# A change to a kernel

A Trainium2 kernel in raw Bass. Each change is traced through the code before it is run; then its result is given, and at the end why.

## The inputs

From the reference program:

~~~python
kernel_name = 'mk_adaln_ffn_d2_seqx_r8_3f1e5d'
~~~

The reference program's inputs, by name, type and shape:

~~~text
x: float32 [64, 32, 512]
itok_B_78_3631: int32 [64]
itok_B_2_6: int32 [64]
L0_cond_log_dt: float32 [32]
L0_cond_C: float32 [32, 64, 2]
L0_cond_log_A_real: float32 [32, 64]
L0_cond_A_imag: float32 [32, 64]
L0_cond_D: float32 [32]
L0_ffn_w1: float32 [1792, 512]
L0_ffn_w1_scale: float32 [14, 4]
L0_ffn_w3: float32 [1792, 512]
L0_ffn_w3_scale: float32 [14, 4]
L0_ffn_w2: float32 [512, 1792]
L0_ffn_w2_scale: float32 [4, 14]
L1_cond_W_gate: float32 [1376, 512]
L1_cond_W_up: float32 [1376, 512]
L1_cond_W_down: float32 [512, 1376]
L1_cond_A_gate: float32 [1, 16, 16, 512]
L1_cond_B_gate: float32 [1, 16, 1376, 16]
L1_cond_A_up: float32 [1, 16, 16, 512]
L1_cond_B_up: float32 [1, 16, 1376, 16]
L1_cond_A_down: float32 [1, 16, 16, 1376]
L1_cond_B_down: float32 [1, 16, 512, 16]
L1_ffn_W: float32 [512, 512]
L1_ffn_b: float32 [512]
~~~

## The kernel

This version passes the check below. Parts that the changes do not touch are left out, as marked.

~~~python
from contextlib import ExitStack
import numpy as np
import concourse.bass as bass
from concourse import mybir
F32 = mybir.dt.float32
F32R = mybir.dt.float32r
BF16 = mybir.dt.bfloat16
I32 = mybir.dt.int32
ALU = mybir.AluOpType
ACT = mybir.ActivationFunctionType
AX = mybir.AxisListType
P = 128
BATCH, HEADS, L = 64, 32, 512
TOK = BATCH * HEADS
KB = L // P
NT = 4
TT = TOK // NT
HPT = HEADS // NT
# ... lines 19 to 27 left out
GT = GB * HEADS
NSTATE = 64
NA, NB = 16, 32
KROW = L + P
YD, GD = 3, 4
ON_VECTOR = (3, 7, 11, 13, 15)
MAGIC = float(3 << 22)
LN2_HI, LN2_LO = 0.693359375, -2.12194440e-4
# ... lines 36 to 41 stand in the diff
    shape[dim] = n
    return ap.to_broadcast(shape)
def build(nc, x_t, par, d_row, length, idx, w0, sc0, w1, tab_a, tab_l, tab_bd, wq, bias, rowbase, out):
    with ExitStack() as top:
        scope = [top]
        def sb(name, shape, dt=F32):
            return scope[0].enter_context(nc.sbuf_tensor(name, shape, dt))
        def sem(name):
            return top.enter_context(nc.semaphore(name))
        krev = [nc.dram_tensor(n, (HEADS, KROW), F32, kind="Internal").ap() for n in ("krev_hi", "krev_lo")]
        ps_gu = [top.enter_context(nc.psum_tensor(f"ps_gu{i}", [P, 512], F32))[:] for i in range(3)]
        ps_d = top.enter_context(nc.psum_tensor("ps_d", [P, 4, 512], F32))
        ps_t = top.enter_context(nc.psum_tensor("ps_t", [P, 512], F32))
# ... lines 55 to 67 left out
        a_hi = sb("a_hi", [P, KB, TOK], F32R)
# ... lines 69 to 75 left out
        dn_hi = sb("dn_hi", [P, 2, L], F32R)
        dn_lo = sb("dn_lo", [P, 2, L], F32R)
        raw = sb("raw", [P, 2, 3, L])
        with ExitStack() as state_space:
            scope[0] = state_space
            par_sb = sb("par_sb", [P, 4, HEADS])
            e3 = sb("e3", [P, 3, HEADS])
            sm = [sb(f"sm{i}", [P, HEADS]) for i in range(8)]
            nri = sb("nri", [P, 2, HEADS])
# ... lines 85 to 91 stand in the diff
        scope[0] = top
        s_act = sb("s_act", [P, 2, TT])
        h_hi = sb("h_hi", [P, 2, TT], F32R)
        h_lo = sb("h_lo", [P, 2, TT], F32R)
# ... lines 96 to 107 left out
        s_chain = sem("s_chain")
# ... lines 109 to 111 left out
            if not (isinstance(n, int) and n == 0):
                eng.wait_ge(s, n)
        def mm3(pe, out_ap, st_hi, st_lo, mv_hi, mv_lo, start, stop, skip=False):
            pe.matmul(out_ap, st_hi, mv_hi, start=start, stop=False, skip_group_check=skip)
# ... lines 116 to 121 stand in the diff
        s_sc0, s_xh, s_xl = sem("s_sc0"), sem("s_xh"), sem("s_xl")
        s_grid, s_sin, s_theta, s_trig, s_sf, s_kp, s_kh, s_kl, s_kz = (sem(n) for n in (
            "s_grid", "s_sin", "s_theta", "s_trig", "s_sf", "s_kp", "s_kh", "s_kl", "s_kz"))
        s_kw = [sem(f"s_kw{t}") for t in range(NT)]
        s_step, s_pw, s_mag, s_plink, s_den = (sem(n) for n in ("s_step", "s_pw", "s_mag", "s_plink", "s_den"))
        s_raw0, s_wsc, s_whg, s_wlg, s_whd, s_wld = ([sem(f"{n}{f}") for f in range(2)] for n in (
            "s_raw0_", "s_wsc", "s_whg", "s_wlg", "s_whd", "s_wld"))
        s_conv, s_cmul, s_yhi, s_ylo = sem("s_conv"), sem("s_cmul"), sem("s_yhi"), sem("s_ylo")
        s_g, s_u, s_silu, s_mul, s_hh, s_hl, s_d = ([sem(f"{n}{f}") for f in range(2)] for n in (
            "s_g", "s_u", "s_silu", "s_mul", "s_hh", "s_hl", "s_d"))
        s_ev, s_evk, s_x1h, s_x1l = sem("s_ev"), sem("s_evk"), sem("s_x1h"), sem("s_x1l")
        s_wall, s_wsum, v_zero = sem("s_wall"), sem("s_wsum"), sem("v_zero")
        c_a, c_tr, c_ah, c_al, c_tp, c_tm, c_th, c_tl = ([sem(f"{n}{i}") for i in range(2)] for n in (
            "c_a", "c_tr", "c_ah", "c_al", "c_tp", "c_tm", "c_th", "c_tl"))
        r_l, r_lt, r_turn = sem("r_l"), sem("r_lt"), sem("r_turn")
        r_bh, r_bl, r_bl0, r_adh, r_adl = sem("r_bh"), sem("r_bl"), sem("r_bl0"), sem("r_adh"), sem("r_adl")
        r_tdm, r_tdh, r_tdl = sem("r_tdm"), sem("r_tdh"), sem("r_tdl")
        r_bd, r_bdh, r_bdl, q_bd = sem("r_bd"), sem("r_bdh"), sem("r_bdl"), sem("q_bd")
        q_td, q_tev = sem("q_td"), sem("q_tev")
        e_b, e_cc, e_qm, e_wp, e_wm, e_wq, e_ss, e_am, e_rt, e_cl, e_qb, e_tp, e_qt = (sem(n) for n in (
            "e_b", "e_cc", "e_qm", "e_wp", "e_wm", "e_wq", "e_ss", "e_am", "e_rt", "e_cl", "e_qb", "e_tp", "e_qt"))
        e_w = [sem(f"e_w{i}") for i in range(2)]
        e_zf, e_xs, e_xt, e_y, e_yb, e_gb, e_op, e_od, e_out = (sem(n) for n in (
            "e_zf", "e_xs", "e_xt", "e_y", "e_yb", "e_gb", "e_op", "e_od", "e_out"))
        ss, am, ra, cc, dq = (sb(n, [P, NSUB]) for n in ("ss", "am", "ra", "cc", "dq"))
        with ExitStack() as layer0:
            scope[0] = layer0
            scale0 = sb("scale0", [P, NF0, 12])
            cmask = sb("cmask", [P, KB, BATCH])
            toep_hi = sb("toep_hi", [P, HPT, L], F32R)
            toep_lo = sb("toep_lo", [P, HPT, L], F32R)
            with ExitStack() as lengths:
                scope[0] = lengths
                len_i = sb("len_i", [P, BATCH], I32)
                len_f = sb("len_f", [P, BATCH])
                pos = sb("pos", [P, KB, BATCH])
# ... lines 158 to 163 stand in the diff
            pow2 = sb("pow2", [P, 9])
            lgrid = sb("lgrid", [P, 64])
            shift = sb("shift", [P, 64])
            dm = sb("dm", [1, 2, HPT, NB])
            onehot = sb("onehot", [1, NA])
            zero = sb("zero", [HEADS, P])
            k_hi = sb("k_hi", [NA, 2, HPT, NB], F32R)
            k_lo = sb("k_lo", [NA, 2, HPT, NB], F32R)
            with ExitStack() as tables:
                scope[0] = tables
                theta = sb("theta", [P, HPT, 64])
                trig = sb("trig", [P, 2, HPT, 64])
# ... lines 176 to 184 left out
        pk = ps_d[0:NA, :, 0:HPT * NB].rearrange("a t (h b) -> a t h b", b=NB)
        a_hi4, a_lo4, acc4 = by_head(a_hi), by_head(a_lo), by_head(acc)
        x1b4 = x1b[:].rearrange("p k (b h) -> p k h b", h=HEADS)
        conv_bank = (ps_t[:], ps_gu[2])
# ... lines 189 to 240 left out
            return lr_raw[:, :, f * 2 * P:(f + 1) * 2 * P]
        def gather(pool, dst, table, group):
            return pool.indirect_dma_start(out=dst, out_offset=None, in_=table,
                                           in_offset=bass.IndirectOffsetOnAxis(ap=group, axis=0))
# ... lines 245 to 253 stand in the diff
                sp.dma_start(scale0[:].rearrange("p f c -> p (f c)"),
                             bass.AP(tensor=sc0.tensor, offset=0, ap=[[0, P], [1, NF0 * 12]])).then_inc(s_sc0, 16)
                for f in range(2):
                    sp.dma_start(raw[:, f].rearrange("p a n -> p (a n)"), w0[f]).then_inc(s_raw0[f], 16)
                sp.wait_ge(s_grid, 1)
                for i in range(2):
                    sp.dma_start(krev[i][:, L:KROW], zero[:]).then_inc(s_kz, 16)
# ... lines 261 to 280 stand in the diff
                for t in range(2, NT):
                    sp.dma_start(x_tile(acc, t), x_tile(x_t, t)).then_inc(s_x[t], 16)
                def weights(c):
                    for f in range(2):
                        sp.wait_ge(s_wlg[f], c)
                        sp.wait_ge(s_wld[f], c)
                        sp.dma_start(raw[:, f].rearrange("p a n -> p (a n)"),
                                     w0[bass.ds(c * 2 + f, 1)].rearrange("a p n -> p (a n)")).then_inc(s_raw0[f], 16)
                weights(1)
                sp.dma_start(rowb[:], rowbase).then_inc(s_rb, 16)
                with nc.allow_non_contiguous_dma(reason="512 small integers"):
                    for b in range(GB):
                        sp.dma_start(ixr[b * RANK:(b + 1) * RANK, :],
                                     bass.AP(tensor=idx.tensor, offset=b, ap=[[0, RANK], [GB, NG]])).then_inc(s_ix, 16)
# ... lines 295 to 297 left out
                sp.wait_ge(s_sf, 3 * NT)
# ... lines 299 to 305 left out
                with sp.Fori(NC0, CL) as c:
                    for f in range(2):
                        sp.wait_ge(s_wlg[f], c + 1)
                        sp.wait_ge(s_wld[f], c + 1)
                        sp.dma_start(raw[:, f].rearrange("p a n -> p (a n)"),
                                     w1[bass.ds(c * 2 + (2 + f - 2 * NC0), 1)].rearrange("a p n -> p (a n)")).then_inc(s_raw0[f], 16)
# ... lines 312 to 319 left out
                sp.dma_start(bias_sb, bass.AP(tensor=bias.tensor, offset=0, ap=[[0, P], [1, L]])).then_inc(e_b, 16)
# ... lines 321 to 325 left out
            def _(pool):
# ... lines 327 to 330 left out
                pool.memset(shift[:], 0.0).then_inc(s_plink, 1)
                for k in range(9):
                    pool.memset(pow2[:, k:k + 1], float(1 << k))
                pool.memset(zero[:], 0.0).then_inc(s_grid, 1)
                pool.memset(dm[:], 0.0)
                pool.memset(onehot[:], 0.0).then_inc(s_grid, 1)
                pool_chain[0] += 1
                pool.wait_ge(s_plink, pool_chain[0])
                pool.memset(shift[:, 0:NA], 0.25)
                pool.memset(shift[0:64, 2 * NA:64], 0.25).then_inc(s_plink, 1)
                pool_chain[0] += 1
                pool.iota(pos[:], [[P, KB], [0, BATCH]], base=P - 1, channel_multiplier=-1,
                          allow_small_or_imprecise_dtypes=True).then_inc(s_grid, 1)
                def link(ins):
# ... lines 345 to 368 stand in the diff
                    if t >= 2:
                        pool.wait_ge(s_sf, 3 * (t - 1))
                    pool.memset(mg[:, :, NA - 1:NA], 1.0)
                    link(pool.memset(mg[:, :, NA + NB - 1:NA + NB], 1.0))
                    for e, first, doublings in ((NA + NB, 0, 5), (NA, 5, 4)):
                        for k in range(doublings):
                            n = 1 << k
# ... lines 376 to 392 stand in the diff
                lm = lmask[:].rearrange("p (b h) -> p b h", h=HEADS)
                pool.affine_select(out=lm, in_=lm, compare_op=ALU.is_ge, fill=0.0, base=0,
                                   pattern=[[-RANK, GB], [0, HEADS]], channel_multiplier=1).then_inc(s_grid, 1)
                pool.wait_ge(s_grid, 5)
                pool.affine_select(out=lm, in_=lm, compare_op=ALU.is_ge, fill=0.0, base=RANK - 1,
                                   pattern=[[RANK, GB], [0, HEADS]], channel_multiplier=-1).then_inc(s_grid, 1)
# ... lines 399 to 406 left out
                pool.tensor_scalar(ixr[:], ixr[:], float(RANK), 0.0, ALU.mult, ALU.add).then_inc(r_row, 1)
                pool.wait_ge(r_row, 1)
                pool.tensor_tensor(rows0[:], ixr[:], rowb[:], ALU.add).then_inc(r_row, 1)
                pool.tensor_tensor(rows[:], ixr[:], rowb[:], ALU.add).then_inc(r_row, 1)
# ... lines 411 to 431 left out
                with pool.Fori(NC0, CL) as c:
# ... lines 433 to 439 left out
                    pool.tensor_scalar(rows[:], rows[:], float(EXP * RANK), 0.0, ALU.add, ALU.add).then_inc(r_next, 1)
# ... lines 441 to 448 left out
                def x_sums(first, end):
                    for s in range(first, end):
# ... lines 451 to 455 left out
                        pool.tensor_tensor(x_sum[s % 3].rearrange("p (k n) -> p k n", k=KB), a_hi[:, :, sl].bitcast(F32),
                                           a_lo[:, :, sl].bitcast(F32), ALU.add).then_inc(e_xs, 1)
# ... lines 458 to 468 left out
                for s in range(NSUB):
# ... lines 470 to 473 left out
                    pool.tensor_tensor(z[:, s], z[:, s], gb[:, s % GD], ALU.add).then_inc(e_op, 1)
            @block.tensor
            def _(pe):
                def state_sums(t):
                    pe.wait_ge(s_sf, 3 * (t + 1))
                    pe.matmul(pk[:, t], onehot[:], dm[:, t % 2], start=True, stop=True)
                    for h in range(HPT):
# ... lines 481 to 491 stand in the diff
                        if q == 1 and t:
                            pe.wait_ge(s_silu[1], t)
                        for i in range(2):
                            hh = 2 * q + i
                            for d in range(KB):
                                lags = slice(L - P * (d + 1), L - P * d)
                                h = t * HPT + hh
                                last = mm3(pe, bank[:, i, d:KB, :], toep_hi[:, hh, lags], toep_lo[:, hh, lags],
                                           a_hi4[:, 0:KB - d, h, :], a_lo4[:, 0:KB - d, h, :],
                                           start=(d == 0), stop=True, skip=True)
                        last.then_inc(s_conv, 1)
                def chunk(c, first, last_chunk):
                    for t in range(NT):
                        m = c * NT + t
                        if first:
                            pe.wait_ge(s_ylo, 4 * (t + 1))
                        for f in range(2):
# ... lines 509 to 512 left out
                            for k in range(KB):
                                mv = (a_hi[:, k, t * TT:(t + 1) * TT], a_lo[:, k, t * TT:(t + 1) * TT])
                                last = mm3(pe, ps_gu[G_BANK[f]], gu_hi[:, f, 0, k], gu_lo[:, f, 0, k], *mv,
# ... lines 516 to 519 left out
                            elif not (first and t == 0):
                                pe.wait_ge(s_mul[0], m)
                            for k in range(KB):
                                mv = (a_hi[:, k, t * TT:(t + 1) * TT], a_lo[:, k, t * TT:(t + 1) * TT])
# ... lines 524 to 536 stand in the diff
                            if t == 0:
                                pe.wait_ge(s_wld[f], c + 1)
                            pe.wait_ge(s_hl[f], m + 1)
                            if f == 0 and not (first and t == 0):
# ... lines 541 to 545 left out
                def first_group(u):
# ... lines 547 to 551 left out
                        pe.wait_ge(s_silu[1], M1)
                    for j in range(2 * KB):
                        last = pe.transpose(first_bank[u][j // KB][:, (j % KB) * P:(j % KB + 1) * P],
                                            ar_raw[:, u, j * P:(j + 1) * P], ident_f[:])
# ... lines 556 to 562 stand in the diff
                    chunk(c, False, False)
                chunk(NC0 - 1, False, True)
                def transposes(u, n):
                    pe.wait_ge(c_a[u], n * 16 + 16)
# ... lines 567 to 570 left out
                def pair(i, last_pair):
                    for u in range(2):
                        first = isinstance(i, int) and i == 0
# ... lines 574 to 735 left out
                x_rows(3)
                products(3, 7)
                quantised(3)
                products(7, NSUB)
# ... lines 740 to 747 stand in the diff
                        act.wait_ge(s_sf, 3 * (t - 1))
                    act.activation(trig[:, t % 2], theta[:], ACT.Sin, scale=TWO_PI).then_inc(s_trig, 1)
                def x_high(t):
                    act.wait_ge(s_x[t], 16)
# ... lines 752 to 781 stand in the diff
                        for f in range(2):
                            act.wait_ge(s_g[f], m + 1)
                            if not (first and t == 0):
                                act.wait_ge(s_hl[f], m)
                            act.activation(s_act[:, f], ps_gu[G_BANK[f]], ACT.Silu).then_inc(s_silu[f], 1)
                            act.wait_ge(s_mul[f], m + 1)
                            if not (first and t == 0):
                                act.wait_ge(s_d[f], m)
                            act.activation(h_hi[:, f], s_act[:, f], ACT.Copy).then_inc(s_hh[f], 1)
                            if t == NT - 1:
                                if last_chunk:
                                    act.wait_ge(s_raw0[f], 16 * (NC0 + 1))
                                else:
                                    act.wait_ge(s_wsc[f], c + 2)
                                act.wait_ge(s_u[f], m + 1)
                                act.activation(gu_hi[:, f].rearrange("p a k n -> p (a k n)"),
                                               raw[:, f, 0:2].rearrange("p a n -> p (a n)"), ACT.Copy).then_inc(s_whg[f], 1)
                        if first and t == 0:
                            kernel_high(2)
                            kernel_high(3)
                        if first and t + 1 < NT:
                            conv_high(t + 1)
                        if first and t + 2 < NT:
                            x_high(t + 2)
                        if last_chunk and t == NT - 1:
                            for u in range(2):
                                act.wait_ge(c_tr[u], 1)
                                for w in range(2):
                                    ins = act.activation(ar_hi[:, u, w * KB:(w + 1) * KB].rearrange("p k n -> p (k n)"),
                                                         first_bank[u][w], ACT.Copy)
                                ins.then_inc(c_ah[u], 1)
                        if t == NT - 1:
                            for f in range(2):
                                act.wait_ge(s_d[f], m + 1)
                                act.activation(dn_hi[:, f], raw[:, f, 2], ACT.Copy).then_inc(s_whd[f], 1)
# ... lines 817 to 820 left out
                def x1_high(g):
                    act.activation(x_group(a_hi, g), x_group(x1b, g), ACT.Copy).then_inc(s_x1h, 1)
# ... lines 823 to 826 left out
                def split(u, n):
                    act.wait_ge(c_tr[u], n + 1)
                    past(act, c_tp[u], n)
                    act.activation(ar_hi[:, u].rearrange("p k n -> p (k n)"), a_bank[u], ACT.Copy).then_inc(c_ah[u], 1)
                def pair(i, last_pair):
                    for u in range(2):
                        first = isinstance(i, int) and i == 0
# ... lines 834 to 836 left out
                        act.activation(t_hi[:, :, bass.ds(i * (2 * GT) + u * GT, GT)],
                                       tm[:, u].rearrange("p (a n) -> p a n", a=2), ACT.Copy).then_inc(c_th[u], 1)
                        if not last_pair:
                            at = bass.ds(i * (2 * GT) + (2 + u) * GT, GT)
                            act.activation(a_hi[:, :, at], x1b[:, :, at], ACT.Copy).then_inc(s_x1h, 1)
# ... lines 842 to 845 left out
                def gate(f, m):
                    act.wait_ge(s_g[f], m + 1)
                    act.wait_ge(s_hl[f], m)
                    act.activation(s_act[:, f], ps_gu[G_BANK[f]], ACT.Silu).then_inc(s_silu[f], 1)
# ... lines 850 to 978 left out
            def _(dve):
                def link(ins):
                    chain[0] += 1
                    ins.then_inc(s_chain, 1)
                    dve.wait_ge(s_chain, chain[0])
                def ts(o, i, a, b, op0, op1=None):
                    link(dve.tensor_scalar(o, i, a, b, op0, op1) if op1 is not None
                         else dve.tensor_scalar(o, i, a, None, op0))
                def tt(o, i, j, op):
                    link(dve.tensor_tensor(o, i, j, op))
                def stt(o, i, s, j, op0, op1):
                    link(dve.scalar_tensor_tensor(out=o, in0=i, scalar=s, in1=j, op0=op0, op1=op1))
                def exp32(o, i, n):
                    xc, k, r, p = (t[:, 0:n] for t in tmp)
                    ki = kint[:, 0:n]
                    ts(xc, i, -87.0, 88.0, ALU.max, ALU.min)
                    ts(k, xc, LOG2E, MAGIC, ALU.mult, ALU.add)
                    ts(k, k, MAGIC, None, ALU.subtract)
                    stt(r, k, -LN2_HI, xc, ALU.mult, ALU.add)
                    stt(r, k, -LN2_LO, r, ALU.mult, ALU.add)
                    ts(p, r, 1.0 / 5040, None, ALU.mult)
                    for c in (1.0 / 720, 1.0 / 120, 1.0 / 24, 1.0 / 6, 0.5, 1.0):
# ... lines 1001 to 1017 stand in the diff
                scale_1 = kint[:, 0:HEADS].bitcast(F32)
                tt(t0, tmp[3][:, 0:HEADS], scale_1, ALU.mult)
                stt(em, scale_1, -1.0, t0, ALU.add, ALU.add)
                dve.wait_ge(s_den, 1)
                link(dve.reciprocal(den, den))
                dve.wait_ge(s_sin, 2)
                sn, sh = trig_small[0], trig_small[1]
                stt(t0, sh, 2.0, sh, ALU.mult, ALU.mult)
# ... lines 1026 to 1038 left out
                def state_tables(t):
                    hs = slice(t * HPT, (t + 1) * HPT)
                    tg, mg, st, fm = trig[:, t % 2], mag[:, t % 2], S[:, t % 2], Fm[:, t % 2]
                    dve.wait_ge(s_trig, t + 1)
                    if t >= 2:
                        dve.wait_ge(s_kp, t - 1)
                    tt(st, bc(c1[:, hs], 2, NA), tg[:, :, 0:NA], ALU.mult)
                    tt(S2[:], bc(c2[:, hs], 2, NA), tg[:, :, NA:2 * NA], ALU.mult)
                    tt(st, st, S2[:], ALU.add)
                    dve.wait_ge(s_mag, t + 1)
                    dve.tensor_tensor(st, st, mg[:, :, 0:NA], ALU.mult).then_inc(s_sf, 1)
# ... lines 1050 to 1058 stand in the diff
                    dve.tensor_tensor(x_tile(a_lo, t), x_tile(acc, t), x_tile(a_hi, t).bitcast(F32), ALU.subtract).then_inc(s_xl, 1)
# ... lines 1060 to 1084 stand in the diff
                    j = 4 * t + q
                    h0 = t * HPT + 2 * q
                    dve.wait_ge(s_yhi, j + 1)
# ... lines 1088 to 1105 stand in the diff
                    dve.tensor_tensor(x_group(a_lo, g), x_group(x1b, g), x_group(a_hi, g).bitcast(F32),
                                      ALU.subtract).then_inc(s_x1l, 1)
                def chunk(c, first, last_chunk):
                    for t in range(NT):
                        m = c * NT + t
                        for f in range(2):
                            dve.wait_ge(s_u[f], m + 1)
                            dve.wait_ge(s_silu[f], m + 1)
                            dve.tensor_tensor(s_act[:, f], s_act[:, f], ps_gu[U_BANK[f]], ALU.mult).then_inc(s_mul[f], 1)
                            dve.wait_ge(s_hh[f], m + 1)
                            if not (first and t == 0):
                                dve.wait_ge(s_d[f], m)
                            dve.tensor_tensor(h_lo[:, f], s_act[:, f], h_hi[:, f].bitcast(F32), ALU.subtract).then_inc(s_hl[f], 1)
                            if t == NT - 1:
                                dve.wait_ge(s_whg[f], c + 2)
                                dve.tensor_tensor(gu_lo[:, f].rearrange("p a k n -> p (a k n)"),
                                                  raw[:, f, 0:2].rearrange("p a n -> p (a n)"),
                                                  gu_hi[:, f].rearrange("p a k n -> p (a k n)").bitcast(F32),
                                                  ALU.subtract).then_inc(s_wlg[f], 1)
                        if first and t == 0:
                            kernel_low(2)
                            kernel_low(3)
                        if first and t + 1 < NT:
                            masked(t + 1)
                        if first and t + 2 < NT:
                            x_low(t + 2)
                        if t == 1 and not last_chunk:
                            for f in range(2):
                                dve.wait_ge(s_raw0[f], c * 16 + 32)
                                w = raw[:, f].rearrange("p a (k n) -> p (a k) n", n=P)
                                sc = scale0[:, bass.ds(c * 2 + (2 + f), 1)].rearrange("p a c -> p (a c)")
                                dve.tensor_tensor(w, w, bc(sc, 2, P), ALU.mult).then_inc(s_wsc[f], 1)
                        if last_chunk and t == NT - 1:
                            for u in range(2):
                                dve.wait_ge(c_ah[u], 1)
                                for w in range(2):
                                    sl = slice(w * KB, (w + 1) * KB)
                                    ins = dve.tensor_tensor(ar_lo[:, u, sl].rearrange("p k n -> p (k n)"), first_bank[u][w],
# ... lines 1144 to 1147 left out
                        hs = slice(t * HPT, (t + 1) * HPT)
                        if last_chunk and t == NT - 1:
                            for b, n in ((0, GB), (GB, GB), (2 * GB, BATCH - 2 * GB)):
                                sl = slice(b, b + n)
                                dve.tensor_tensor(x1b4[:, :, hs, sl], acc4[:, :, hs, sl], ps_heads[:, :, :, sl],
                                                  ALU.add).then_inc(s_evk if n == GB else s_ev, 1)
# ... lines 1154 to 1156 left out
                        elif last_chunk:
                            dve.tensor_tensor(x1b4[:, :, hs], acc4[:, :, hs], ps_heads, ALU.add).then_inc(s_ev, 1)
                        else:
                            dve.tensor_tensor(x_tile(acc, t), x_tile(acc, t), ps_d[:], ALU.add).then_inc(s_ev, 1)
                        if t == NT - 1:
                            for f in range(2):
# ... lines 1163 to 1170 stand in the diff
                dve.wait_ge(s_id, 2)
                dve.tensor_copy(ident_b[:], ident_f[:]).then_inc(s_id, 1)
                dve.wait_ge(s_wall, 16)
                dve.tensor_reduce(wsum[:], w_all[:], AX.X, ALU.add, apply_absolute_value=True).then_inc(s_wsum, 1)
# ... lines 1175 to 1177 left out
                def split(u, n):
                    dve.wait_ge(c_ah[u], n + 1)
                    dve.tensor_tensor(ar_lo[:, u].rearrange("p k n -> p (k n)"), a_bank[u],
                                      ar_hi[:, u].rearrange("p k n -> p (k n)").bitcast(F32), ALU.subtract).then_inc(c_al[u], 1)
                def pair(i, last_pair):
                    for u in range(2):
                        first = isinstance(i, int) and i == 0
# ... lines 1185 to 1188 left out
                        dve.tensor_tensor(tm[:, u].rearrange("p (a n) -> p a n", a=2), t_bank[u],
                                          bc(lmask[:], 1, 2), ALU.mult).then_inc(c_tm[u], 1)
                        dve.wait_ge(c_th[u], i + 1)
                        at = bass.ds(i * (2 * GT) + u * GT, GT)
                        dve.tensor_tensor(t_lo[:, :, at], tm[:, u].rearrange("p (a n) -> p a n", a=2),
                                          t_hi[:, :, at].bitcast(F32), ALU.subtract).then_inc(c_tl[u], 1)
                        if not last_pair:
                            ahead = bass.ds(i * (2 * GT) + (2 + u) * GT, GT)
                            dve.wait_ge(s_x1h, 2 * i + (u + 3))
                            dve.tensor_tensor(a_lo[:, :, ahead], x1b[:, :, ahead], a_hi[:, :, ahead].bitcast(F32),
                                              ALU.subtract).then_inc(s_x1l, 1)
# ... lines 1200 to 1203 left out
                def link(ins):
                    chain[0] += 1
                    ins.then_inc(s_chain, 1)
                    dve.wait_ge(s_chain, chain[0])
                def up(f, m):
                    dve.wait_ge(s_u[f], m + 1)
                    dve.wait_ge(s_silu[f], m + 1)
                    dve.tensor_tensor(s_act[:, f], s_act[:, f], ps_gu[U_BANK[f]], ALU.mult).then_inc(s_mul[f], 1)
                def hidden_low(f, m):
                    dve.wait_ge(s_hh[f], m + 1)
                    dve.tensor_tensor(h_lo[:, f], s_act[:, f], h_hi[:, f].bitcast(F32), ALU.subtract).then_inc(s_hl[f], 1)
# ... lines 1215 to 1220 left out
                def td_add(t, r):
                    dve.wait_ge(q_td, r + 2)
                    ts = td[:, t * TT:(t + 1) * TT]
                    dve.tensor_tensor(ts, ts, ps_t[:], ALU.add).then_inc(q_tev, 1)
                def b_split(n):
                    for f in range(2):
                        dve.wait_ge(r_bh, n + f + 1)
                        ins = dve.tensor_tensor(b_lo[:, f], b_rows(f), b_hi[:, f].bitcast(F32), ALU.subtract)
# ... lines 1229 to 1410 left out
~~~

## The check

Each version is built for the chip and then run in the instruction-level simulator with its race detector on. The run must end, and the outputs must be finite and agree with the reference within bounds. A version can fail by a data race, a semaphore race, a deadlock, NaN or inf, wrong values, a read of memory that it has not written, or a refusal by the build. The simulator fills memory that was never written with NaN and refuses most reads of bytes that still belong to an earlier tile. The race detector takes semaphore waits and drains, with what follows from them, as order. Queue order serves between TensorE's matmuls and transposes, except in the row-tile case below; on another engine it does not order a compute instruction's write after an earlier compute instruction's read, whatever the distance. It also counts as data races, when nothing orders them, two engines on one PSUM bank and 32-partition quadrant, reads included; two matmuls from different row tiles of one tiling mode into one bank and quadrant; and two Pool instructions in which different Q7 cores both read or both write the same 16 partitions, the cores being counted from each operand's start partition. A wait on an engine's compute instruction covers its earlier compute instructions. Most reads of SBUF or PSUM bytes last written under another tensor's name are refused, padding included.

## Change 1, to the kernel above

~~~diff
--- before.py
+++ after.py
@@ -36,6 +36,7 @@
 LOG2E = 1.4426950408889634
 TWO_PI = 6.283185
 EPS = 1e-5
+BUSY = 14
 def bc(ap, dim, n):
     ap = ap.unsqueeze(dim)
     shape = list(ap.shape)
@@ -85,7 +86,6 @@
             wri = sb("wri", [P, 2, HEADS])
             prod = sb("prod", [P, 2, 2, HEADS])
             pin = sb("pin", [P, 9, HEADS])
-            pw = sb("pw", [P, 9, HEADS])
             tmp = [sb(f"tmp{i}", [P, 9 * HEADS]) for i in range(4)]
             kint = sb("kint", [P, 9 * HEADS], I32)
             trig_small = (sb("sin1", [P, HEADS])[:], sb("sin2", [P, HEADS])[:])
@@ -116,6 +116,7 @@
             pe.matmul(out_ap, st_hi, mv_lo, start=False, stop=False, skip_group_check=skip)
             return pe.matmul(out_ap, st_lo, mv_hi, start=False, stop=stop, skip_group_check=skip)
         s_par, s_drow, s_len, s_ix, s_rb, s_id = (sem(n) for n in ("s_par", "s_drow", "s_len", "s_ix", "s_rb", "s_id"))
+        s_par2, s_kf, s_th, s_tl = (sem(n) for n in ("s_par2", "s_kf", "s_th", "s_tl"))
         r_row, r_next = sem("r_row"), sem("r_next")
         s_x = [sem(f"s_x{t}") for t in range(NT)]
         s_T = [sem(f"s_T{q}") for q in range(4)]
@@ -158,6 +159,9 @@
             scope[0] = layer0
             ytmp = sb("ytmp", [P, 2, 2, KB * BATCH])
             coef = [sb(f"coef{i}", [P, HEADS]) for i in range(2)]
+            turns = sb("turns", [P, HEADS])
+            pw = sb("pw", [P, 9, HEADS])
+            k_f = sb("k_f", [NA, HPT, NB])
             drow = sb("drow", [1, HEADS])
             ixr = sb("ixr", [P, NG], I32)
             rowb = sb("rowb", [P, NG], I32)
@@ -245,9 +249,9 @@
         with nc.Block() as block:
             @block.sync
             def _(sp):
-                sp.dma_start(e3[:, 2], par[:, 2]).then_inc(s_par, 16)
                 sp.dma_start(par_sb[:, 0:2], par[:, 0:2]).then_inc(s_par, 16)
-                sp.dma_start(par_sb[:, 2:4], par[:, 3:5]).then_inc(s_par, 16)
+                sp.dma_start(e3[:, 2], par[:, 2]).then_inc(s_par2, 16)
+                sp.dma_start(par_sb[:, 2:4], par[:, 3:5]).then_inc(s_par2, 16)
                 sp.dma_start(x_tile(acc, 0), x_tile(x_t, 0)).then_inc(s_x[0], 16)
                 sp.dma_start(drow[:], d_row).then_inc(s_drow, 16)
                 sp.dma_start(len_i[:], bass.AP(tensor=length.tensor, offset=0, ap=[[0, P], [1, BATCH]])).then_inc(s_len, 16)
@@ -261,20 +265,26 @@
                 def kernel_rows(t):
                     hs = slice(t * HPT, (t + 1) * HPT)
                     for s_half, half, dst in ((s_kh, k_hi, krev[0]), (s_kl, k_lo, krev[1])):
-                        sp.wait_ge(s_half, t + 1)
+                        sp.wait_ge(s_half, t)
                         sp.dma_start(dst[hs, 0:L].rearrange("h (a b) -> a h b", b=NB), half[:, t % 2].bitcast(F32)).then_inc(s_kw[t], 16)
+                def first_toeplitz():
+                    sp.wait_ge(s_kf, 1)
+                    sp.dma_start(krev[0][0:HPT, 0:L].rearrange("h (a b) -> a h b", b=NB), k_f[:]).then_inc(s_kw[0], 16)
+                    sp.wait_ge(s_kw[0], 16)
+                    sp.wait_ge(s_kz, 32)
+                    for q in range(4):
+                        sp.dma_start(toep_lo[:, 2 * q:2 * q + 2].bitcast(F32),
+                                     bass.AP(tensor=krev[0].tensor, offset=2 * q * KROW,
+                                             ap=[[1, P], [KROW, 2], [1, L]])).then_inc(s_T[q], 16)
                 def toeplitz(t):
                     sp.wait_ge(s_kw[t], 32)
                     for q in range(4):
-                        if t:
-                            sp.wait_ge(s_conv, 4 * (t - 1) + q + 1)
+                        sp.wait_ge(s_conv, 4 * (t - 1) + q + 1)
                         for i, dst in enumerate((toep_hi, toep_lo)):
                             sp.dma_start(dst[:, 2 * q:2 * q + 2].bitcast(F32),
                                          bass.AP(tensor=krev[i].tensor, offset=(t * HPT + 2 * q) * KROW,
                                                  ap=[[1, P], [KROW, 2], [1, L]])).then_inc(s_T[q], 16)
-                kernel_rows(0)
-                sp.wait_ge(s_kz, 32)
-                toeplitz(0)
+                first_toeplitz()
                 sp.dma_start(x_tile(acc, 1), x_tile(x_t, 1)).then_inc(s_x[1], 16)
                 kernel_rows(1)
                 toeplitz(1)
@@ -345,24 +355,10 @@
                     pool_chain[0] += 1
                     ins.then_inc(s_plink, 1)
                     pool.wait_ge(s_plink, pool_chain[0])
-                def ts(o, i, a, b, op0, op1=None):
-                    link(pool.tensor_scalar(o, i, a, b, op0, op1) if op1 is not None
-                         else pool.tensor_scalar(o, i, a, 0.0, op0, ALU.add))
                 def tt(o, i, j, op):
                     link(pool.tensor_tensor(o, i, j, op))
                 dt, ea, ai_in = e3[:, 0], e3[:, 1], e3[:, 2]
-                r0, den, d2 = sm[3][:], sm[4][:], sm[5][:]
-                def angles(t):
-                    hs = slice(t * HPT, (t + 1) * HPT)
-                    if t:
-                        pool.wait_ge(s_trig, t)
-                    if t >= 2:
-                        pool.wait_ge(s_sf, 3 * (t - 1))
-                    rnd = trig[:, t % 2]
-                    tt(theta[:], bc(r0[:, hs], 2, 64), bc(lgrid[:], 1, HPT), ALU.mult)
-                    tt(theta[:], theta[:], bc(shift[:], 1, HPT), ALU.add)
-                    ts(rnd, theta[:], MAGIC, MAGIC, ALU.add, ALU.subtract)
-                    pool.tensor_tensor(theta[:], theta[:], rnd, ALU.subtract).then_inc(s_theta, 1)
+                den, d2 = sm[4][:], sm[5][:]
                 def magnitudes(t):
                     hs = slice(t * HPT, (t + 1) * HPT)
                     mg = mag[:, t % 2]
@@ -376,17 +372,12 @@
                             tt(mg[:, :, e - 2 * n:e - n], mg[:, :, e - n:e], bc(pw[:, first + k, hs], 2, n), ALU.mult)
                     pool.sem_inc(s_mag, 1)
                 pool.wait_ge(s_step, 1)
-                angles(0)
                 tt(den, ea, ea, ALU.mult)
                 tt(d2, ai_in, ai_in, ALU.mult)
                 tt(den, den, d2, ALU.add)
                 pool.tensor_scalar(den, den, 0.5, 0.0, ALU.mult, ALU.add).then_inc(s_den, 1)
-                angles(1)
                 pool.wait_ge(s_pw, 1)
-                magnitudes(0)
-                magnitudes(1)
-                for t in range(2, NT):
-                    angles(t)
+                for t in range(NT):
                     magnitudes(t)
                 pool.memset(lmask[:], 0.5).then_inc(s_grid, 1)
                 pool.wait_ge(s_grid, 4)
@@ -481,11 +472,23 @@
                         last = pe.matmul(pk[:, t, h, :], S[:, t % 2, h, :], Fm[:, t % 2, h, :], start=False, stop=True,
                                          skip_group_check=True)
                     last.then_inc(s_kp, 1)
+                def busy_array():
+                    pe.wait_ge(s_xh, 1)
+                    pe.wait_ge(s_kw[0], 16)
+                    for k in range(BUSY):
+                        pe.matmul(ps_gu[0], a_hi[:, k % KB, 0:P], a_hi[:, k % KB, 0:TT], start=True, stop=True)
                 def conv(t):
                     pe.wait_ge(s_xl, t + 1)
                     for q in range(4):
                         j = 4 * t + q
-                        pe.wait_ge(s_T[q], 32 * (t + 1))
+                        if t == 0 and q == 2:
+                            state_sums(1)
+                        if t == 1 and q >= 2:
+                            state_sums(q)
+                        if t:
+                            pe.wait_ge(s_T[q], 32 * t + 16)
+                        else:
+                            pe.wait_ge(s_tl, q + 1)
                         bank = conv_bank[q % 2].rearrange("p (i k b) -> p i k b", i=2, k=KB)
                         if j >= 2:
                             pe.wait_ge(s_cmul, j - 1)
@@ -524,13 +527,10 @@
                                 last = mm3(pe, ps_gu[U_BANK[f]], gu_hi[:, f, 1, k], gu_lo[:, f, 1, k], *mv,
                                            start=(k == 0), stop=(k == KB - 1))
                             last.then_inc(s_u[f], 1)
-                        if first and t == 0:
-                            for n in range(2, NT):
-                                state_sums(n)
                         if first and t + 1 < NT:
                             conv(t + 1)
                         if first and t == 0:
-                            pe.wait_ge(s_kl, NT)
+                            pe.wait_ge(s_kl, NT - 1)
                         for f in range(2):
                             if last_chunk and t == NT - 1:
                                 first_group(f)
@@ -556,7 +556,7 @@
                     last.then_inc(c_tr[u], 1)
                 pe.wait_ge(s_grid, 2)
                 state_sums(0)
-                state_sums(1)
+                busy_array()
                 conv(0)
                 chunk(0, True, False)
                 with pe.Fori(1, NC0 - 1) as c:
@@ -740,8 +740,8 @@
             @block.scalar
             def _(act):
                 act.wait_ge(s_step, 1)
-                act.activation(trig_small[0], sm[3][:], ACT.Sin, scale=TWO_PI).then_inc(s_sin, 1)
-                act.activation(trig_small[1], sm[3][:], ACT.Sin, scale=TWO_PI / 2).then_inc(s_sin, 1)
+                act.activation(trig_small[0], turns[:], ACT.Sin, scale=TWO_PI).then_inc(s_sin, 1)
+                act.activation(trig_small[1], turns[:], ACT.Sin, scale=TWO_PI / 2).then_inc(s_sin, 1)
                 def sines(t):
                     act.wait_ge(s_theta, t + 1)
                     if t >= 2:
@@ -752,30 +752,35 @@
                     act.activation(x_tile(a_hi, t), x_tile(acc, t), ACT.Copy).then_inc(s_xh, 1)
                 def kernel_high(t):
                     act.wait_ge(s_kp, t + 1)
-                    if t >= 2:
-                        act.wait_ge(s_kw[t - 2], 32)
+                    if t == 3:
+                        act.wait_ge(s_kw[1], 32)
                     act.activation(k_hi[:, t % 2], pk[:, t], ACT.Copy).then_inc(s_kh, 1)
+                def conv_high(t, pairs=(0, 1, 2, 3)):
+                    for q in pairs:
+                        h0 = t * HPT + 2 * q
+                        act.wait_ge(s_cmul, 4 * t + q + 1)
+                        act.activation(a_hi4[:, :, h0:h0 + 2].rearrange("p k h b -> p h k b"),
+                                       ytmp[:, q % 2].rearrange("p h (k b) -> p h k b", k=KB), ACT.Copy).then_inc(s_yhi, 1)
                 sines(0)
                 x_high(0)
                 sines(1)
-                kernel_high(0)
-                sines(2)
-                kernel_high(1)
-                sines(3)
+                act.wait_ge(s_kp, 1)
+                act.activation(k_f[:], pk[:, 0], ACT.Copy).then_inc(s_kf, 1)
                 for f in range(2):
                     act.wait_ge(s_wsc[f], 1)
                     act.activation(gu_hi[:, f].rearrange("p a k n -> p (a k n)"),
                                    raw[:, f, 0:2].rearrange("p a n -> p (a n)"), ACT.Copy).then_inc(s_whg[f], 1)
+                    for q in (2 * f, 2 * f + 1):
+                        act.wait_ge(s_T[q], 16)
+                        act.activation(toep_hi[:, 2 * q:2 * q + 2], toep_lo[:, 2 * q:2 * q + 2].bitcast(F32),
+                                       ACT.Copy).then_inc(s_th, 1)
                     act.activation(dn_hi[:, f], raw[:, f, 2], ACT.Copy).then_inc(s_whd[f], 1)
-                def conv_high(t):
-                    for q in range(4):
-                        h0 = t * HPT + 2 * q
-                        act.wait_ge(s_cmul, 4 * t + q + 1)
-                        act.activation(a_hi4[:, :, h0:h0 + 2].rearrange("p k h b -> p h k b"),
-                                       ytmp[:, q % 2].rearrange("p h (k b) -> p h k b", k=KB), ACT.Copy).then_inc(s_yhi, 1)
-                conv_high(0)
+                conv_high(0, (0,))
+                kernel_high(1)
+                conv_high(0, (1, 2, 3))
                 x_high(1)
-                act.wait_ge(s_mag, NT)
+                sines(2)
+                sines(3)
                 def chunk(c, first, last_chunk):
                     for t in range(NT):
                         m = c * NT + t
@@ -1001,17 +1006,33 @@
                         stt(p, p, c, r, ALU.add, ALU.mult)
                     ts(ki, k, 127.0, float(1 << 23), ALU.add, ALU.mult)
                     stt(o, p, 1.0, ki.bitcast(F32), ALU.add, ALU.mult)
-                dve.wait_ge(s_par, 48)
+                dve.wait_ge(s_par, 16)
                 exp32(e3[:, 0:2].rearrange("p a h -> p (a h)"), par_sb[:, 0:2].rearrange("p a h -> p (a h)"), 2 * HEADS)
                 dt, ea, ai_in = e3[:, 0], e3[:, 1], e3[:, 2]
-                ar, ai, ut, r0, den, d2, em, t0 = (t[:] for t in sm)
+                ar, ai, ut, _, den, d2, em, t0 = (t[:] for t in sm)
+                r0 = turns[:]
                 c1, c2 = coef[0][:], coef[1][:]
+                dve.wait_ge(s_par2, 32)
                 tt(ai, ai_in, dt, ALU.mult)
                 ts(ut, ai, 0.15915494309189535, None, ALU.mult)
                 ts(r0, ut, MAGIC, MAGIC, ALU.add, ALU.subtract)
                 dve.tensor_tensor(r0, ut, r0, ALU.subtract).then_inc(s_step, 1)
+                def angles(t):
+                    hs = slice(t * HPT, (t + 1) * HPT)
+                    rnd = trig[:, t % 2]
+                    if t:
+                        dve.wait_ge(s_trig, t)
+                    if t >= 2:
+                        dve.wait_ge(s_sf, 3 * (t - 1))
+                    tt(theta[:], bc(r0[:, hs], 2, 64), bc(lgrid[:], 1, HPT), ALU.mult)
+                    tt(theta[:], theta[:], bc(shift[:], 1, HPT), ALU.add)
+                    ts(rnd, theta[:], MAGIC, MAGIC, ALU.add, ALU.subtract)
+                    dve.tensor_tensor(theta[:], theta[:], rnd, ALU.subtract).then_inc(s_theta, 1)
                 stt(ar, ea, -1.0, dt, ALU.mult, ALU.mult)
                 dve.wait_ge(s_grid, 1)
+                dve.wait_ge(s_plink, 2)
+                dve.wait_ge(s_step, 1)
+                angles(0)
                 tt(pin[:], bc(ar, 1, 9), bc(pow2[:], 2, HEADS), ALU.mult)
                 exp32(pw[:].rearrange("p a h -> p (a h)"), pin[:].rearrange("p a h -> p (a h)"), 9 * HEADS)
                 dve.sem_inc(s_pw, 1)
@@ -1050,9 +1071,9 @@
                     dve.tensor_copy(dm[:, t % 2, :, NB - 1], drow[:, hs]).then_inc(s_sf, 1)
                     dve.tensor_tensor(fm, tg[:, :, 2 * NA:64], mg[:, :, NA:NA + NB], ALU.mult).then_inc(s_sf, 1)
                 def kernel_low(t):
-                    dve.wait_ge(s_kh, t + 1)
-                    if t >= 2:
-                        dve.wait_ge(s_kw[t - 2], 32)
+                    dve.wait_ge(s_kh, t)
+                    if t == 3:
+                        dve.wait_ge(s_kw[1], 32)
                     dve.tensor_tensor(k_lo[:, t % 2], pk[:, t], k_hi[:, t % 2].bitcast(F32), ALU.subtract).then_inc(s_kl, 1)
                 def x_low(t):
                     dve.wait_ge(s_xh, t + 1)
@@ -1060,25 +1081,21 @@
                 dve.wait_ge(s_drow, 16)
                 dve.wait_ge(s_grid, 2)
                 link(dve.memset(onehot[:, NA - 1:NA], 1.0))
-                state_tables(0)
-                state_tables(1)
-                kernel_low(0)
-                x_low(0)
-                kernel_low(1)
-                dve.wait_ge(s_len, 16)
-                link(dve.tensor_copy(len_f[:], len_i[:]))
-                dve.wait_ge(s_grid, 3)
-                link(dve.tensor_tensor(cmask[:], pos[:], bc(len_f[:], 1, KB), ALU.is_lt))
-                dve.wait_ge(s_sc0, 16)
-                for f in range(2):
+                def first_scale(f):
                     dve.wait_ge(s_raw0[f], 16)
                     w = raw[:, f].rearrange("p a (k n) -> p (a k) n", n=P)
                     dve.tensor_tensor(w, w, bc(scale0[:, f], 2, P), ALU.mult).then_inc(s_wsc[f], 1)
-                def first_weights(f):
+                def first_toeplitz_low(q):
+                    dve.wait_ge(s_th, q + 1)
+                    pair = toep_lo[:, 2 * q:2 * q + 2]
+                    dve.tensor_tensor(pair, pair.bitcast(F32), toep_hi[:, 2 * q:2 * q + 2].bitcast(F32),
+                                      ALU.subtract).then_inc(s_tl, 1)
+                def first_gate_up_low(f):
                     dve.wait_ge(s_whg[f], 1)
                     dve.tensor_tensor(gu_lo[:, f].rearrange("p a k n -> p (a k n)"), raw[:, f, 0:2].rearrange("p a n -> p (a n)"),
                                       gu_hi[:, f].rearrange("p a k n -> p (a k n)").bitcast(F32),
                                       ALU.subtract).then_inc(s_wlg[f], 1)
+                def first_down_low(f):
                     dve.wait_ge(s_whd[f], 1)
                     dve.tensor_tensor(dn_lo[:, f], raw[:, f, 2], dn_hi[:, f].bitcast(F32), ALU.subtract).then_inc(s_wld[f], 1)
                 def low_half(t, q):
@@ -1088,18 +1105,19 @@
                     hv = a_hi4[:, :, h0:h0 + 2].rearrange("p k h b -> p h k b").bitcast(F32)
                     dve.tensor_tensor(a_lo4[:, :, h0:h0 + 2].rearrange("p k h b -> p h k b"),
                                       ytmp[:, q % 2].rearrange("p h (k b) -> p h k b", k=KB), hv, ALU.subtract).then_inc(s_ylo, 1)
+                def mask(t, q):
+                    j = 4 * t + q
+                    dve.wait_ge(s_conv, j + 1)
+                    if j >= 2:
+                        dve.wait_ge(s_yhi, j - 1)
+                        dve.wait_ge(s_ylo, j - 1)
+                    dve.tensor_tensor(ytmp[:, q % 2], conv_bank[q % 2].rearrange("p (i n) -> p i n", i=2),
+                                      bc(cmask[:].rearrange("p k b -> p (k b)"), 1, 2), ALU.mult).then_inc(s_cmul, 1)
                 def masked(t):
                     for q in range(4):
-                        dve.wait_ge(s_conv, 4 * t + q + 1)
-                        if 4 * t + q >= 2:
-                            dve.wait_ge(s_yhi, 4 * t + q - 1)
-                            dve.wait_ge(s_ylo, 4 * t + q - 1)
-                        dve.tensor_tensor(ytmp[:, q % 2], conv_bank[q % 2].rearrange("p (i n) -> p i n", i=2),
-                                          bc(cmask[:].rearrange("p k b -> p (k b)"), 1, 2), ALU.mult).then_inc(s_cmul, 1)
+                        mask(t, q)
                         if q:
                             low_half(t, q - 1)
-                        if t == 0 and q < 2:
-                            first_weights(q)
                     low_half(t, 3)
                 def x1_low(g):
                     dve.wait_ge(s_x1h, g + 1)
@@ -1163,8 +1181,37 @@
                                 dve.wait_ge(s_whd[f], c + 2)
                                 dve.tensor_tensor(dn_lo[:, f], raw[:, f, 2], dn_hi[:, f].bitcast(F32),
                                                   ALU.subtract).then_inc(s_wld[f], 1)
-                masked(0)
+                state_tables(0)
+                x_low(0)
+                angles(1)
+                dve.wait_ge(s_len, 16)
+                link(dve.tensor_copy(len_f[:], len_i[:]))
+                dve.wait_ge(s_grid, 3)
+                link(dve.tensor_tensor(cmask[:], pos[:], bc(len_f[:], 1, KB), ALU.is_lt))
+                dve.wait_ge(s_sc0, 16)
+                first_scale(0)
+                first_toeplitz_low(0)
+                state_tables(1)
+                first_toeplitz_low(1)
+                first_scale(1)
+                first_gate_up_low(0)
+                mask(0, 0)
+                first_toeplitz_low(2)
+                mask(0, 1)
+                first_toeplitz_low(3)
+                low_half(0, 0)
+                kernel_low(1)
+                first_gate_up_low(1)
+                mask(0, 2)
+                low_half(0, 1)
+                mask(0, 3)
+                low_half(0, 2)
+                low_half(0, 3)
+                for f in range(2):
+                    first_down_low(f)
+                angles(2)
                 x_low(1)
+                angles(3)
                 for n in range(2, NT):
                     state_tables(n)
                 chunk(0, True, False)
~~~

### Trace

1. Hunks in order.
 - `BUSY = 14`.
 - `pw` moves from `state_space` to layer0. New there: `turns`, `k_f` [16,8,32]. New semaphores: `s_par2`, `s_kf`, `s_th`, `s_tl`.
 - SP: parameter DMAs split over `s_par`/`s_par2`. `kernel_rows` waits `t` instead of `t + 1`. `first_toeplitz` loads only `toep_lo` from `krev[0]`.
 - Pool: `angles` is removed and `magnitudes(0..3)` run in a row.
 - PE: `busy_array` on `ps_gu[0]`. In `conv`, `state_sums(1)` sits at t=0,q=2 and `state_sums(q)` at t=1,q>=2. `s_T` thresholds change, `s_tl` is used for t=0, and the `state_sums(2..3)` loop before `conv(1)` is gone. `s_kl` threshold is NT-1.
 - Act: `k_f` copy, `toep_hi` copies, `conv_high` with pairs, `sines(2)`/`sines(3)` later, `s_mag` wait removed.
 - DVE: `angles` added, `kernel_low` counts shifted, first-tile work split into small functions and reordered.

2. Parameters. Does `s_par` at 16 cover what `exp32` reads? It reads `par_sb[:, 0:2]`, the only DMA on `s_par`. `e3[:, 2]` is read after `dve.wait_ge(s_par2, 32)`, which needs both other DMAs. Pool reads `ai_in` after `s_step`, which DVE raises after that wait.

3. Storage. `s_act`, `h_hi` and `h_lo` come after `state_space` closes and can reuse its bytes. Act's `s_mag` wait is gone, so may Pool still be reading `pw` when `s_act` is written? `pw` and `turns` now live in layer0. Pool's remaining reads there (`ea`, `ai_in`, `den`, `d2`) precede `s_den`, on which DVE waits before the state tables. Closed. `k_f`, `turns` and `pw` add 2304 B per partition; the SBUF total cannot be formed from the printed lines.

4. `angles` on DVE. `shift` and `lgrid` come from Pool. `s_plink` reaches 2 on the last `shift` memset if its count starts at 0 (its start is in left-out lines). `s_grid >= 1` and `s_plink >= 2` are both waited. `theta` is rewritten only after `s_trig >= t`. `trig[:, 0]` is rewritten by `angles(2)` after `s_sf >= 3`, the completion of `state_tables(0)`, and `trig[:, 1]` by `angles(3)` after `s_sf >= 6`. `turns` is covered by `dve.wait_ge(s_step, 1)`.

5. First Toeplitz. Act writes `k_f` after `s_kp >= 1`. SP waits `s_kf`, stores it, waits `s_kw[0]` at 16 and `s_kz` at 32, then loads `toep_lo`; the furthest index is 127+511=638, inside KROW=640. Act copies after `s_T[q] >= 16`, and DVE subtracts in place after `s_th >= q+1`. PE waits `s_tl >= q+1`. The pair is ordered. `toeplitz(1)` overwrites after `s_conv >= q+1`. `s_T[q]` then becomes 16+32=48, matching `32 * t + 16`; for t=3 it is 112.

6. `busy_array` reads `a_hi[:, k, 0:512]`, written by `x_high(0)` and waited as `s_xh >= 1`. It writes `ps_gu[0]`, which the printed conversion code does not use (`conv_bank` is `ps_t` and `ps_gu[2]`). The next `a_hi` write is `conv_high`, after `s_cmul`, which follows `s_conv` on PE.

7. Kernel halves. `s_kh` and `s_kl` count t=1,2,3 as 1,2,3; the waits `t` and `NT - 1` fit. Slot 1 is reused at t=3 after `s_kw[1] >= 32`. Slot 0 is first used at t=2, so it needs no wait.

8. First tile schedule, by values.
 - DVE: `state_tables(0)`, `x_low(0)`, `angles(1)`, cmask, `first_scale(0)`, `first_toeplitz_low(0)` (needs `s_th` 1; Act gives it after `s_wsc[0]` and `s_T[0]`), `state_tables(1)` giving `s_sf`=6, low(1), `first_scale(1)`.
 - PE: q=0 and q=1 run with `s_tl` 1 and 2. At q=2 `state_sums(1)` finds `s_sf`=6 and gives `s_kp`=2.
 - Act: `conv_high` q=0 after `s_cmul` 1, then `kernel_high(1)` with `s_kp`=2.
 - DVE: `kernel_low(1)` follows, then `mask(0,2)` with `s_conv` 3. PE q=2 needed `s_cmul >= 1` and q=3 needed >= 2; both were given by `mask(0,0)` and `mask(0,1)`.
 This tile completes with `s_cmul`=4.

9. Between tiles. `angles(2)`, `x_low(1)` (Act's `x_high(1)`), `angles(3)` (needs `s_trig` 3 from `sines(2)`), `state_tables(2)` (`s_kp >= 1`, `s_mag >= 3`) and `state_tables(3)` (`s_kp >= 2`) all get through. `s_sf`=12 and `s_kp`=2 still.

10. `chunk(0)`, t=0, then `conv(1)` on PE. Can `s_kp` reach 4 in time?
 - q=0, j=4: `s_cmul >= 3` holds. q=1, j=5: `s_cmul >= 4` holds, and `s_silu[1] >= 1` comes from Act.
 - q=2, j=6: `state_sums(2)` runs, `s_kp`=3. Then `pe.wait_ge(s_cmul, j - 1)` asks for 5.
 - The fifth `s_cmul` increment is `mask(1, 0)` inside `masked(1)`.
 - In DVE's `chunk`, the order is `kernel_low(2)`, `kernel_low(3)`, then `masked(t + 1)`. `kernel_low(3)` waits `s_kh >= 3`.
 - The third `s_kh` is Act's `kernel_high(3)`, which waits `act.wait_ge(s_kp, 4)`.
 - The fourth `s_kp` is `state_sums(3)`, placed at q=3 of `conv(1)`, behind the q=2 matmuls that wait for `s_cmul` 5.

11. Is there a way out of this ring? `s_cmul` is raised only in `mask`; the first tile raised it four times. No other call to `state_sums(3)` exists, since the loop over `range(2, NT)` before `conv(1)` was removed. DVE cannot pass its own semaphore wait. The cycle is PE (`s_cmul` 5) → DVE (`s_kh` 3) → Act (`s_kp` 4) → PE. It does not depend on timing.

12. Remaining places. PSUM banks before that point: Act reads `ps_d` bank 0 for `k_f`; PE's next writes go to `ps_gu[0]` and the conv banks. `state_sums(1)` uses bank 1, read by Act, then by DVE after `s_kh` 1. Down-projection writes to `ps_d` come after `s_kl >= 3`, never reached. No race was found on the way there.

13. Weighing. The renumbered counts, in-place split and storage moves hold as printed. The certain fault is the placement of `state_sums(3)` behind a wait that needs `mask(1, 0)`, which is queued behind `kernel_low(3)`. The version is expected to stop in `conv(1)` of chunk 0 with PE, Act and DVE waiting on each other.

Verdict before the run: it deadlocks (chance of passing: 3 in 100).

### Result

The version deadlocked.

~~~text
DeadlockException: Deadlock detected!
simulate(): machine quiescent with 40 timeline(s) still parked — deadlock:
  core 0 I-119: parked on SemWait { wait: SyncWait { sync_type: semaphore, id: 154, ant_name: Some("s_conv"), wait_mode: sem_ge_imm, wait_value: Some(7), wait_reg: None }, receive_overhead_ns: 0 }
  core 0 I-3601: parked on SemWait { wait: SyncWait { sync_type: semaphore, id: 129, ant_name: Some("s_kp"), wait_mode: sem_ge_imm, wait_value: Some(4), wait_reg: None }, receive_overhead_ns: 4 }
  core 0 I-389: parked on SemWait { wait: SyncWait { sync_type: semaphore, id: 171, ant_name: Some("s_d1"), wait_mode: sem_ge_imm, wait_value: Some(24), wait_reg: None }, receive_overhead_ns: 8 }
  core 0 I-4538: parked on SemWait { wait: SyncWait { sync_type: semaphore, id: 130, ant_name: Some("s_kh"), wait_mode: sem_ge_imm, wait_value: Some(3), wait_reg: None }, receive_overhead_ns: 11 }
  core 0 I-873: parked on SemWait { wait: SyncWait { sync_type: semaphore, id: 155, ant_name: Some("s_cmul"), wait_mode: sem_ge_imm, wait_value: Some(5), wait_reg: None }, receive_overhead_ns: 29 }
[cut]
~~~

## Trying a fix

Steps 10 and 11 found this ring. I-873 is PE at `s_cmul` 5, I-4538 DVE at `s_kh` 3 and I-3601 Act at `s_kp` 4. The list is cut. `state_sums(3)` must precede the wait for 5; q=0 and q=1 of `conv(1)` keep both sums spread.

~~~diff
--- before.py
+++ after.py
@@ -484,6 +484,6 @@
                         if t == 0 and q == 2:
                             state_sums(1)
-                        if t == 1 and q >= 2:
-                            state_sums(q)
+                        if t == 1 and q < 2:
+                            state_sums(q + 2)
                         if t:
                             pe.wait_ge(s_T[q], 32 * t + 16)
~~~

Both sums now need only `s_sf` 9 and 12, which DVE raises before its `chunk(0)`, so `s_kp` reaches 4 while `s_cmul` is still 4. They write `ps_d` banks 2 and 3, and the down projection still waits for `s_kl` 3. No count changes. The remaining risk is a fault that the deadlock hid, such as storage reuse or a table race resting on left-out lines; the printed waits make a pass likely. Chance of passing: 85 in 100.

The patched version passed the check.

The run confirms that the order of `state_sums` was the fault; it used the simulator, not a chip. The patch cures it, giving up the placement at q=2 and q=3. Two words are too strong. "need only `s_sf` 9 and 12": both sums stand behind `conv(1)`'s wait for `s_xl` 2, and `state_sums(3)` also stands behind q=0's waits, `s_T[0]` 48 and `s_cmul` 3. "must precede the wait for 5": moving `kernel_low(3)` behind `mask(1, 0)` on DVE is another place.

## Why change 1 failed

The deciding rule comes from the code: each of the three queues stops at a wait whose increment comes from an instruction that stands behind the next queue's own unmet wait. Before the change, the loop over `range(2, NT)` in PE's `chunk` ran `state_sums(2)` and `state_sums(3)` before `conv(1)`, so neither stood behind a wait for `mask(1, 0)`. A chip would hang too; the Trainium skill's page on debugging hangs names an unsatisfiable set of semaphore waits as a usual cause.

The trace in hindsight. The forecast was right. Step 10 decided it, by running `conv(1)` on PE against DVE's and Act's program order; step 11 closed the exits. Step 9's claim that everything before that point gets through is borne out, since all three engines reached these waits. The patched version passed with only the place of the two sums altered. Step 4's `s_plink` start rests on left-out lines, as it said, and step 3 formed no SBUF total; the build went through to simulation.

To carry over. When a producer such as `state_sums` is moved between waits on one queue, follow each wait now ahead of it to its increment, and check that no queue needed for that increment must first consume the moved producer's result.
